# A change to a kernel

A Trainium2 kernel in raw Bass. Each change is traced through the code before it is run; then its result is given, and at the end why.

## The inputs

From the reference program:

~~~python
kernel_name = 'mk_gnn_resnorm_d1_gnn_r32_179265'
_drawn_inputs = setup_inputs
def setup_inputs(seed: int=0):
    np.random.seed(seed)
    _w = jnp.asarray
    def _rec_inputs():
        import jax
        import jax.numpy as jnp
        _gk = jax.random.key(seed)
        x = -0.0003713 + 1 * jax.random.normal(jax.random.fold_in(_gk, 1), (3125, 128), jnp.float32)
        src = jax.random.randint(jax.random.fold_in(_gk, 2), (50000,), 0, 3125, jnp.int32)
        dst = jax.random.randint(jax.random.fold_in(_gk, 3), (50000,), 0, 3125, jnp.int32)
        _o = jnp.argsort(dst, stable=True)
        src = src[_o]
        dst = dst[_o]
        return (x, src, dst)
    x, src, dst = _rec_inputs()
    def _L0_gnn_setup():
        import jax, jax.numpy as jnp
        import numpy as np
        N_NODES = 3125
        N_EDGES = 18750
        H = 128
        NUM_STEPS = 5
        key = jax.random.key(seed)
        ks = jax.random.split(key, 8)
        s = 0.05
        return {'x': jax.random.normal(ks[0], (N_NODES, H), dtype=jnp.float32), 'edge_index': jax.random.randint(ks[1], (2, N_EDGES), 0, N_NODES, dtype=jnp.int64), 'W_msg': jax.random.normal(ks[2], (H, H), dtype=jnp.float32) * s, 'b_msg': jax.random.normal(ks[3], (H,), dtype=jnp.float32) * s, 'W_ih': jax.random.normal(ks[4], (3 * H, H), dtype=jnp.float32) * s, 'W_hh': jax.random.normal(ks[5], (3 * H, H), dtype=jnp.float32) * s, 'b_ih': jax.random.normal(ks[6], (3 * H,), dtype=jnp.float32) * s, 'b_hh': jax.random.normal(ks[7], (3 * H,), dtype=jnp.float32) * s}
    _L0_gnn_all = _L0_gnn_setup()
    _L0_gnn_in = {k: v for k, v in _L0_gnn_all.items() if k in ('W_msg', 'b_msg', 'W_ih', 'W_hh', 'b_ih', 'b_hh')}
    del _L0_gnn_all
    return {'x': x, 'src': src, 'dst': dst, 'L0_gnn_W_msg': _L0_gnn_in['W_msg'], 'L0_gnn_b_msg': _L0_gnn_in['b_msg'], 'L0_gnn_W_ih': _L0_gnn_in['W_ih'], 'L0_gnn_W_hh': _L0_gnn_in['W_hh'], 'L0_gnn_b_ih': _L0_gnn_in['b_ih'], 'L0_gnn_b_hh': _L0_gnn_in['b_hh']}
def setup_inputs(seed=0):
    import zlib
    import numpy as np
    out = dict(_drawn_inputs(seed))
    spreads = {}
    factors = {}
    for name, (base, spread) in spreads.items():
        noise = np.random.default_rng([zlib.crc32(name.encode()), seed]).standard_normal(out[name].shape)
        drawn = base * np.exp(spread * noise) if base else spread * noise
        out[name] = jnp.asarray(drawn.astype(out[name].dtype))
    for name, factor in factors.items():
        out[name] = (out[name] * factor).astype(out[name].dtype)
    return out
~~~

## The kernel

This version passes the check below. Parts that the changes do not touch are left out, as marked.

~~~python
from contextlib import ExitStack
import concourse.bass as bass
from concourse import mybir
ALU = mybir.AluOpType
ACT = mybir.ActivationFunctionType
F32 = mybir.dt.float32
F32R = mybir.dt.float32r
F16 = mybir.dt.float16
BF16 = mybir.dt.bfloat16
I32 = mybir.dt.int32
U16 = mybir.dt.uint16
P = 128
H = 128
STEPS = 5
EPS = 1e-5
ROUND = 1.5 * 2.0 ** 23
GROUP = 16
RANGES = P // GROUP
WIN = 384
CHUNKS = WIN // P
REPEAT = 128
BANKS = 8
BANK = 512
PAIR = 2
LAG = 2
COUNT_BANKS = (6, 7)
RING = 3
SLOTS = 4
MIXED_SLOTS = 5
LINE = 32
R_BANK, Z_BANK, IN_BANK, HN_BANK = 0, 1, 2, 7
AGG_BANKS = (4, 5)
MSG_BANKS = (3, 6)
MIXED_BANK = 6
LEGS = (("upper", 0), ("lower", 0), ("upper", 1), ("mixed", 3), ("upper", 2), ("lower", 1), ("lower", 2))
ORDER = (0, 1, 2, 3, 4, 5, 6, 12, 7, 8, 9, 10, 11)
EARLY = 8
def gnn_kernel(nc, x, src, dst, w_msg, b_msg, w_ih, w_hh, b_ih, b_hh, out):
    N = x.shape[0]
    E = src.shape[0]
    KT = -(-N // P)
    GT = P // GROUP
    TAIL = N - (KT - 1) * P
    GLAST = -(-TAIL // GROUP)
    KLAST = GLAST * GROUP
    NG = (KT - 1) * GT + GLAST
    SETS = 2
    GS = NG // SETS
    RB = NG * GROUP // RANGES
    HB = RB // 2
    NP = RANGES * RB
    WORDS = NP // 2
    DR = 125
    DW = E // DR
    UNITS = -(-KT // 2)
    RW = 2 * WORDS // len(LEGS)
    BLOCKS = WORDS // RW
    REST = WORDS - BLOCKS * RW
    assert GS * SETS == NG and NP == NG * GROUP and NP >= N and DR * DW == E and 2 * REST == RW <= BANK
    assert (KT - 1) % 2 == 0 and 2 * BLOCKS == COUNT_BANKS[0] and 2 * KLAST == P and WIN > 2 * REPEAT
    with ExitStack() as ctx:
        def sb(name, shape, dt):
            return ctx.enter_context(nc.sbuf_tensor(name, shape, dt))
        def sem(name):
            return ctx.enter_context(nc.semaphore(name))
        def lines(size):
            return -(-size // LINE) * LINE
        TILE = WORDS * 4
        AT_PARTS = KT * TILE
        AT_S = AT_PARTS + KT * 2 * H * 4
        STAGE = 2 * GT * HB * 4
        ARENA = lines(nc.sbuf_base)
        def at(name, shape, dt, offset):
            return nc.alloc_sbuf_tensor_at(name, shape, dt, offset=ARENA + offset)
        top = [AT_S]
        def following(name, shape, dt):
            size = 2 if dt in (F16, BF16, U16) else 4
            for n in shape[1:]:
                size *= n
            tensor = at(name, shape, dt, top[0])
            top[0] += lines(size)
            return tensor
        A = at("A", [P, KT, WORDS], F32R, 0)
# ... lines 84 to 88 left out
        parts = at("parts", [P, KT, 2, H], F32R, AT_PARTS)
        parts_f32 = parts[:, :, :, :].rearrange("p k t h -> p (k t h)").bitcast(F32).rearrange(
            "p (k t h) -> p k t h", k=KT, t=2)
# ... lines 92 to 112 left out
        def work(name, n):
            tensor = at(name, [P, n], F32, where[0])
            where[0] += lines(n * 4)
            return tensor[:, :]
# ... lines 117 to 122 left out
        x_nodes = at("x_nodes", [P, KT, H], F32, 0)
        w_raw = at("w_raw", [P, 7, P], F32, KT * H * 4)
        edge_at = [lines(KT * H * 4 + 7 * P * 4)]
        def prep(name, n, dt):
            tensor = at(name, [P, n], dt, edge_at[0])
            edge_at[0] += lines(n * 4)
            return tensor[:, :]
        dst_rows = prep("dst_rows", DW, I32)
        below = prep("below", NG, F32)
        thr_row = prep("thr_row", NG, F32)
        row_of = prep("row_of", SETS * DW, I32).rearrange("p (s w) -> p s w", s=SETS)
        win_dst = prep("win_dst", SETS * WIN, I32).rearrange("p (s w) -> p s w", s=SETS)
        win_src = prep("win_src", SETS * WIN, I32).rearrange("p (s w) -> p s w", s=SETS)
        key = prep("key", SETS * WIN, F32).rearrange("p (s w) -> p s w", s=SETS)
        valid = prep("valid", SETS * WIN, F32).rearrange("p (s w) -> p s w", s=SETS)
        rng = prep("rng", SETS * WIN, F32).rearrange("p (s w) -> p s w", s=SETS)
        rowin = prep("rowin", SETS * WIN, F32).rearrange("p (s w) -> p s w", s=SETS)
        place_c, place_q, word_side = prep("place_c", WIN, I32), prep("place_q", WIN, I32), prep("word_side", WIN, F32)
        def gen(name, n, dt=F32):
            return prep(name, n, dt)
        g_msg = gen("g_msg", KT * H).rearrange("p (k h) -> p k h", k=KT)
        g_agg, g_iota, g_hot = gen("g_agg", NP), gen("g_iota", NP), gen("g_hot", NP)
        g_src, g_c, g_q = gen("g_src", DW, I32), gen("g_c", DW, I32), gen("g_q", DW, I32)
        g_row, g_last, g_edge, g_zero = gen("g_row", DW), gen("g_last", DW), gen("g_edge", H), gen("g_zero", P)
        g_index, g_idle = gen("g_index", 1, I32), gen("g_idle", 2)
        assert edge_at[0] <= (KT - 2) * TILE
        final = at("final", [P, KT, WORDS], F32, 0)
        y = final[:, :, 0:H]
        res = final[:, :, H:2 * H]
        stats = final[:, :, 2 * H:2 * H + 6]
        mv = final[:, :, 2 * H + 8:2 * H + 10]
# ... lines 154 to 156 left out
        arena = sb("arena", [P, (top[0] + ARENA - nc.sbuf_base + LINE) // 4], F32)
        hT = sb("hT", [P, NP], F32)
        ident = sb("ident", [P, P], F32)
        wT = sb("wT", [P, 7, P], F32)
        bmsg = sb("bmsg", [P, H], F32)
        small = sb("small", [P, 32], F32)
        assert arena is not None
        PS = ctx.enter_context(nc.psum_tensor("PS", [P, BANKS, BANK], F32))
# ... lines 165 to 170 left out
        before = small[0:GS, 13:15]
# ... lines 172 to 179 left out
        def span(flat, b):
            kind, i = LEGS[b]
            if kind == "mixed":
                return flat.rearrange("p (s w) -> p s w", s=2)[:, :, BLOCKS * RW:WORDS]
            lo = (WORDS if kind == "lower" else 0) + i * RW
            return flat[:, lo:lo + RW]
        def like(flat, b):
            return flat.rearrange("p (s w) -> p s w", s=2) if LEGS[b][0] == "mixed" else flat
        def leg_of(p):
            side, w = divmod(p, WORDS)
            return LEGS.index(("mixed", BLOCKS) if w >= BLOCKS * RW else (("upper", "lower")[side], w // RW))
        def updates_for(lo, hi):
            return 1 + max(leg_of(p) for p in range(lo, min(hi, NP)))
        dst_in, x_in, w_in, b_in = (sem(n) for n in ("dst_in", "x_in", "w_in", "b_in"))
# ... lines 194 to 205 left out
        h_ready, msg_made, msg32_ready, high_ready, parts_ready = (
            sem(n) for n in ("h_ready", "msg_made", "msg32_ready", "high_ready", "parts_ready"))
# ... lines 208 to 222 left out
        messages = nc.dram_tensor("messages", (N, H), F32, kind="Internal").ap()
        MU = -(-KT // 4)
        def by_place(nodes, tiles):
            whole = nodes[0:(KT - 1) * P, :].rearrange("(k q c) h -> q c k h", q=GT, c=GROUP)
            pairs = [(whole[q], tiles[q:P:GT, 0:KT - 1, :]) for q in range(GT)]
            for q in range(-(-TAIL // GROUP)):
                n = min(GROUP, TAIL - q * GROUP)
                first_node = (KT - 1) * P + q * GROUP
                pairs.append((nodes[first_node:first_node + n, :], tiles[q:q + GLAST * (n - 1) + 1:GLAST, KT - 1, :]))
            return pairs
        dst_2d = dst.rearrange("(a b) -> a b", b=DW)
        src_2d = src.rearrange("(a b) -> a b", b=DW)
        MOVES = GT + -(-TAIL // GROUP)
        def width(u):
            return min(2, KT - 2 * u)
        def groups(k):
            return GT if k < KT - 1 else GLAST
        def stores(k):
            return 16 * RANGES * (k // 2 + 1)
        def unit_needs(i):
            u = ORDER[i]
            return updates_for(2 * P * u, 2 * P * (u + 1))
        IN_FIRST = {2: (0,), 4: (1, 2), 6: (3, 4)}
        AT_PIECE = {6: (8, 9), 7: (10,), 8: (11,), 9: (12,)}
        AT_PIECE_FIRST = {1: (5,), 2: (6,), 3: (7,), 6: (8, 9), 7: (10,), 8: (11,), 9: (12,)}
        def late_units(t):
            return range(5 if t == 1 else EARLY, UNITS)
        PIECES = UNITS
        EXPANDED = tuple(b for b in range(len(LEGS)) if LEGS[b][0] != "upper")
        def piece(t, b, e):
            return ((t - 1) * len(EXPANDED) + EXPANDED.index(b)) * PIECES + e
        def slot_free(t, b, e):
            order, e_before = divmod(piece(t, b, e) - SLOTS, PIECES)
            if e_before == PIECES - 1:
                return agg_made, order // len(EXPANDED) * len(LEGS) + EXPANDED[order % len(EXPANDED)] + 1
            return ring_used, order * (PIECES - 1) + e_before + 1
        def tiles_of(e):
            return slice(2 * ORDER[e], 2 * ORDER[e] + width(ORDER[e]))
        def piece_out(t, b, e, lo=0, hi=RW):
            return ring[:, piece(t, b, e) % SLOTS, 0:width(ORDER[e]), lo:hi]
        QUADS = -(-KT // 4)
        IN_LEG = {4: (0,), 6: (1, 2)}
        AFTER = (3, 6, 4, 5)
        TURNS = (0, 1, 2) + AFTER
        def quad(g):
            return range(4 * g, min(4 * g + 4, KT)), (KLAST if 4 * g == KT - 1 else P)
        RES_ORDER = tuple(k for g in TURNS for k in quad(g)[0])
        LEAVING = tuple(k for k in RES_ORDER[4:] if k < KT - 1)
        def leave(k):
            return out[k * P:(k + 1) * P, :].rearrange("(q c) h -> c q h", q=GT, c=GROUP), res[:, k, :]
        def msg32(t, i):
            buffer = msg32_first[:, :, :, :] if t == 0 else msg32_later
            return buffer[:, (t * UNITS + i) % 2, :, :]
        def msg_bank(t, i):
            return MSG_BANKS[(t * UNITS + i) % 2]
        block = ctx.enter_context(nc.Block())
        @block.sync
        def _(sp):
            sp.dma_start(dst_rows[0:DR, :], dst_2d).then_inc(dst_in, 16)
            sp.wait_ge(tail_zeroed, 1)
            for nodes, places in by_place(x, x_nodes):
                sp.dma_start(places, nodes).then_inc(x_in, 16)
            sp.wait_ge(flag_set, 1)
            fast = sp.value_load(flag, min_val=0, max_val=1)
            with sp.If(fast == 1):
                for k in range(KT - 1):
                    sp.wait_ge(count_kept, GT * (k + 1))
                    for r in range(RANGES):
                        sp.dma_start(A_words[:, k, r * HB:(r + 1) * HB],
                                     stage[r * GROUP:(r + 1) * GROUP, k % 2, :, :]).then_inc(stored[k % 2], 16)
                sp.wait_ge(count_kept, NG)
                sp.wait_ge(spread_used, (KT - LAG) * BLOCKS)
                for r in range(RANGES):
                    sp.dma_start(A_words[0:KLAST, KT - 1, r * HB:(r + 1) * HB],
                                 stage[r * GROUP:(r + 1) * GROUP, 0, 0:GLAST, :]).then_inc(stored[0], 16)
                sp.wait_ge(stored[0], stores(KT - 1))
                sp.dma_start(A_words[KLAST:P, KT - 1, :], A_words[0:KLAST, KT - 1, :]).then_inc(doubled, 16)
                sp.wait_ge(agg_made, (STEPS - 2) * len(LEGS) + 2)
                sp.wait_ge(y_zeroed, 1)
                for nodes, places in by_place(x, y):
                    sp.dma_start(places, nodes).then_inc(x2_in, 16)
            with sp.Else():
                sp.dma_start(g_src[0:DR, :], src_2d).then_inc(gs_src_in, 16)
                with sp.Fori(0, STEPS) as t:
                    sp.wait_ge(gs_msg_kept, t * MU + (MU + 1))
                    for nodes, places in by_place(messages, g_msg):
                        sp.dma_start(nodes, places).then_inc(gs_msg_stored, 16)
                sp.wait_ge(gs_msg_stored, 16 * MOVES * STEPS + 16)
                sp.wait_ge(gs_gates_made, STEPS * RANGES)
                sp.wait_ge(y_zeroed, 1)
                for nodes, places in by_place(x, y):
                    sp.dma_start(places, nodes).then_inc(x2_in, 16)
            tiles, _ = quad(0)
            sp.wait_ge(res_made, len(tiles))
            whole = out[0:len(tiles) * P, :].rearrange("(k q c) h -> q c k h", q=GT, c=GROUP)
            for q in range(GT):
                sp.dma_start(whole[q], res[q:P:GT, 0:len(tiles), :]).then_inc(out_stored, 16)
            for k in LEAVING[0::2]:
                sp.wait_ge(res_made, RES_ORDER.index(k) + 1)
                sp.dma_start(*leave(k)).then_inc(out_stored, 16)
            sp.wait_ge(out_stored, 16 * (GT + len(LEAVING[0::2])))
        @block.gpsimd
        def _(pool):
            nc.gpsimd.memset(x_nodes[:, KT - 1, :], 0.0).then_inc(tail_zeroed, 1)
            nc.gpsimd.iota(thr_row[0:DR, :], pattern=[[GROUP, NG]], base=0, channel_multiplier=0,
                           allow_small_or_imprecise_dtypes=True)
            nc.gpsimd.iota(thr_part, pattern=[[GROUP * GS, SETS]], base=0, channel_multiplier=GROUP,
                           allow_small_or_imprecise_dtypes=True)
            nc.gpsimd.memset(ones, 1.0).then_inc(consts_made, 1)
            nc.gpsimd.memset(ident[:, :], 0.0).then_inc(zeroed, 1)
            pool.wait_ge(zeroed, 1)
            nc.gpsimd.affine_select(out=ident[:, :], in_=ident[:, :], compare_op=ALU.not_equal, fill=1.0,
                                    base=0, pattern=[[-1, P]], channel_multiplier=1).then_inc(consts_made, 1)
            nc.gpsimd.iota(iota_row, pattern=[[1, RB]], base=0, channel_multiplier=0,
                           allow_small_or_imprecise_dtypes=True)
            nc.gpsimd.iota(iota_key.rearrange("p m c -> p (m c)"), pattern=[[1, P], [0, PAIR * CHUNKS]], base=1,
                           channel_multiplier=0, allow_small_or_imprecise_dtypes=True)
            nc.gpsimd.memset(eps, EPS).then_inc(consts_made, 1)
            pool.wait_ge(rows_set, 1)
            for s in range(SETS):
                nc.gpsimd.indirect_dma_start(
                    out=row_of[0:GS, s, :], out_offset=None, in_=dst_2d,
                    in_offset=bass.IndirectOffsetOnAxis(ap=row_i[:, s:s + 1], axis=0)).then_inc(rows_in, 16)
            pool.wait_ge(starts_set, 1)
            for s in range(SETS):
                for data, to in ((dst_2d, win_dst), (src_2d, win_src)):
                    nc.gpsimd.indirect_dma_start(
                        out=to[0:GS, s, :], out_offset=None, in_=data,
                        in_offset=bass.IndirectOffsetOnAxis(ap=start_i[:, s:s + 1], axis=1)).then_inc(windows_in[s], 16)
            pool.wait_ge(flag_set, 1)
            fast = pool.value_load(flag, min_val=0, max_val=1)
            with pool.If(fast == 1):
                pool.wait_ge(counted, NG)
                for k in range(KT - 1):
                    if k == KT - 2:
                        pool.wait_ge(stored[k % 2], stores(k))
                    if k >= MIXED_SLOTS:
                        pool.wait_ge(mixed_used, k - MIXED_SLOTS + 1)
                    nc.gpsimd.tensor_copy(mixed[:, k % MIXED_SLOTS, REST:RW], A_low[:, k, BLOCKS * RW:WORDS]).then_inc(mixed_low, 1)
                k = KT - 1
                pool.wait_ge(stored[0], stores(k))
                pool.wait_ge(mixed_used, k - MIXED_SLOTS + 1)
                nc.gpsimd.tensor_copy(mixed[0:KLAST, k % MIXED_SLOTS, REST:RW],
                                      A_low[0:KLAST, k, BLOCKS * RW:WORDS]).then_inc(mixed_low, 1)
                pool.wait_ge(n_made, len(LEGS))
                pool.wait_ge(doubled, 16)
                for t in range(1, STEPS):
                    for b in EXPANDED:
                        for e in range(PIECES):
                            if t == STEPS - 1 and LEGS[b][0] == "mixed" and e == SLOTS:
                                pool.wait_ge(agg_made, (STEPS - 2) * len(LEGS) + 2)
                                nc.gpsimd.memset(y[:, KT - 1, :], 0.0).then_inc(y_zeroed, 1)
                            if piece(t, b, e) >= SLOTS:
                                pool.wait_ge(*slot_free(t, b, e))
                            lo = LEGS[b][1] * RW
                            if LEGS[b][0] == "mixed":
                                nc.gpsimd.tensor_copy(piece_out(t, b, e, REST, RW), A_low[:, tiles_of(e), lo:WORDS]).then_inc(ring_made, 1)
                            else:
                                nc.gpsimd.tensor_copy(piece_out(t, b, e), A_low[:, tiles_of(e), lo:lo + RW]).then_inc(ring_made, 1)
            with pool.Else():
                nc.gpsimd.iota(g_iota, pattern=[[1, NP]], base=0, channel_multiplier=0,
                               allow_small_or_imprecise_dtypes=True)
                nc.gpsimd.memset(g_zero, 0.0).then_inc(gs_consts, 1)
                def hold_wait(n):
                    pool.wait_ge(gs_idle, n)
                    nc.gpsimd.tensor_tensor(g_idle[:, 1:2], g_idle[:, 0:1], g_idle[:, 0:1], ALU.add).then_inc(gs_idle, 1)
                nc.gpsimd.memset(g_idle[:, 0:1], 0.0).then_inc(gs_idle, 1)
                with pool.Fori(0, STEPS) as t:
                    pool.wait_ge(gs_msg_stored, t * (16 * MOVES) + (16 * MOVES + 16))
                    hold_wait(t * (DW + 1) + 1)
                    with pool.Fori(0, DW) as e:
                        pool.wait_ge(gs_index, t * DW + (e + 1))
                        hold_wait(t * (DW + 1) + (e + 2))
                        nc.gpsimd.indirect_dma_start(
                            out=g_edge[0:DR, :], out_offset=None, in_=messages,
                            in_offset=bass.IndirectOffsetOnAxis(ap=g_index[0:DR, :], axis=0)).then_inc(gs_edges_in, 16)
                pool.wait_ge(gs_edges_in, 16 * DW * STEPS)
                pool.wait_ge(gs_gates_made, STEPS * RANGES)
                nc.gpsimd.memset(y[:, KT - 1, :], 0.0).then_inc(y_zeroed, 1)
            pool.wait_ge(res_made, RES_ORDER.index(KT - 1) + 1)
            for nodes, places in by_place(out, res)[GT:]:
                pool.dma_start(nodes, places).then_inc(tail_stored, 16)
            pool.wait_ge(tail_stored, 16 * (MOVES - GT))
        @block.tensor
        def _(pe):
            def message(t, i):
                u = ORDER[i]
                n_before = t * UNITS + i
                if t > 0:
                    pe.wait_ge(h_ready, (t - 1) * len(LEGS) + unit_needs(i))
                if n_before >= 2:
                    pe.wait_ge(msg32_ready, n_before - 1)
                for k in range(2 * u, 2 * u + width(u)):
                    for side in range(2 if k == KT - 1 else 1):
                        n = KLAST if k == KT - 1 else P
                        mm = pe.matmul(PS[side * n:(side + 1) * n, msg_bank(t, i), k % 2 * H:(k % 2 + 1) * H],
                                       hT[:, k * P:k * P + n], wT[:, 6, :], start=True, stop=True)
                mm.then_inc(msg_made, 1)
            def turn_back(g):
                tiles, n = quad(g)
                place = TURNS.index(g)
                if place >= 2:
                    pe.wait_ge(y_made, place - 1)
                for k in tiles:
                    mm = pe.transpose(PS[0:n, MSG_BANKS[place % 2], (k % 4) * P:(k % 4 + 1) * P],
                                      hT[:, k * P:k * P + n], ident[:, :])
                mm.then_inc(out_turned, 1)
            pe.wait_ge(consts_made, 1)
            pe.wait_ge(below_made, 1)
            for s in range(SETS):
                mm = pe.matmul(PS[0:GS, 0, s:s + 1], below[0:DR, s * GS:(s + 1) * GS], ones[0:DR, :],
                               start=True, stop=True)
            mm.then_inc(rows_counted, 1)
            pe.wait_ge(consts_made, 3)
            pe.wait_ge(w_in, 48)
            for g in range(7):
                mm = pe.transpose(PS[:, 6 + g // 4, (g % 4) * P:(g % 4 + 1) * P], w_raw[:, g, :], ident[:, :])
            mm.then_inc(w_turned, 1)
            pe.wait_ge(x_in, 16 * MOVES)
            for k in range(KT):
                b = k // 4
                if k % 4 == 0 and b >= 2:
                    pe.wait_ge(x_kept, b - 1)
                n = KLAST if k == KT - 1 else P
                mm = pe.transpose(PS[:, 4 + b % 2, (k % 4) * P:(k % 4) * P + n], x_nodes[0:n, k, :], ident[0:n, 0:n])
                if k % 4 == 3 or k == KT - 1:
                    mm.then_inc(x_turned, 1)
            pe.wait_ge(w_kept, 1)
            pe.wait_ge(x_kept, -(-KT // 4))
            for u in range(len(MSG_BANKS)):
                message(0, u)
            for s in range(SETS):
                pe.wait_ge(keys_made, s + 1)
                for a, t in enumerate((key, rowin)):
                    for c in range(CHUNKS):
                        mm = pe.transpose(PS[:, (0, 1, 4, 5)[2 * s + a], c * GS:(c + 1) * GS],
                                          t[0:GS, s, c * P:(c + 1) * P], ident[0:GS, 0:GS])
                mm.then_inc(keys_turned, 1)
            pe.wait_ge(matched_made, 1)
            for s in range(SETS):
                mm = pe.matmul(PS[0:1, 7, 0:1], matched[:, s:s + 1], ones[0:GS, :], start=(s == 0), stop=(s == 1))
            mm.then_inc(matched_summed, 1)
            for u in range(len(MSG_BANKS), UNITS):
                message(0, u)
            pe.wait_ge(flag_set, 1)
            fast = pe.value_load(flag, min_val=0, max_val=1)
            with pe.If(fast == 1):
                def count(g):
                    pe.wait_ge(hots_ready, g + 1)
                    if g >= 2:
                        pe.wait_ge(count_kept, g - 1)
                    for c in range(CHUNKS):
                        mm = pe.matmul(PS[:, COUNT_BANKS[g % 2], 0:RB], hot_key[:, g // PAIR % 2, :, g % PAIR * CHUNKS + c],
                                       hot_row[:, g % RING, c, :], start=(c == 0), stop=(c == CHUNKS - 1))
                    mm.then_inc(counted, 1)
                def both_parts(k, bank, moving, start=False, stop=False):
                    n = KLAST if k == KT - 1 else P
                    for part in range(2):
                        mm = pe.matmul(PS[:, bank, 0:RW], parts[0:n, k, part, :], moving[0:n],
                                       start=start and part == 0, stop=stop and part == 1, skip_group_check=True)
                    return mm
                def upper(k, j, stop=False):
                    return both_parts(k, j, A[:, k, j * RW:(j + 1) * RW], start=k == 0, stop=stop)
                def lower(k, j, buffer, stop=False):
                    return both_parts(k, BLOCKS + j, buffer[:, j, :], start=k == 0, stop=stop)
                def lower_now(k, j):
                    pe.wait_ge(spread_made, k * BLOCKS + j + 1)
                    lower(k, j, spread).then_inc(spread_used, 1)
                def mixed_now(k):
                    pe.wait_ge(mixed_low, k + 1)
                    pe.wait_ge(mixed_high, k + 1)
                    return both_parts(k, MIXED_BANK, mixed[:, k % MIXED_SLOTS, :], start=k == 0, stop=k == KT - 1)
                pe.wait_ge(parts_ready, UNITS)
                for k in range(KT):
                    for q in range(groups(k)):
# ... lines 498 to 523 left out
                for j in range(BLOCKS):
                    upper(KT - 1, j, stop=True).then_inc(first_made, 1)
                for j in range(BLOCKS):
                    pe.wait_ge(last_made, j + 1)
                    lower(KT - 1, j, spread_last, stop=True).then_inc(first_made, 1)
                mixed_now(KT - 1).then_inc(first_made, 1)
                def gates(t, b, units=()):
# ... lines 531 to 545 left out
                    for g, bank in enumerate((R_BANK, Z_BANK)):
                        pe.matmul(like(PS[:, bank, 0:RW], b), wT[:, 3 + g, :], hb, start=True, stop=False)
                        mm = pe.matmul(like(PS[:, bank, 0:RW], b), wT[:, g, :], gb, start=False, stop=True)
                    mm.then_inc(rz_made, 1)
                    for i in units:
                        message(t + 1, i)
                    if done:
                        pe.wait_ge(pre_ready, done)
                    pe.matmul(like(PS[:, HN_BANK, 0:RW], b), wT[:, 5, :], hb, start=True, stop=True)
                    pe.matmul(like(PS[:, IN_BANK, 0:RW], b), wT[:, 2, :], gb, start=True, stop=True).then_inc(n_made, 1)
                for b in range(len(LEGS)):
                    gates(0, b, IN_FIRST.get(b, ()))
                def product(t, b, e):
# ... lines 559 to 571 left out
                    if e == PIECES - 1:
                        mm.then_inc(agg_made, 1)
                    elif kind != "upper":
                        mm.then_inc(ring_used, 1)
                def step(t):
                    last = t == STEPS - 1
                    for b in range(len(LEGS)):
# ... lines 579 to 581 left out
                        for e in range(PIECES):
                            if b == 0:
                                for i in (AT_PIECE_FIRST if t == 1 else AT_PIECE).get(e, ()):
                                    message(t, i)
                                pe.wait_ge(parts_ready, t * UNITS + e + 1)
                            if b > 0 and e == PIECES // 2:
                                gates(t, b - 1)
# ... lines 589 to 602 left out
            with pe.Else():
                pe.wait_ge(gs_consts, 1)
                pe.wait_ge(h_ready, RANGES)
                with pe.Fori(0, STEPS) as t:
                    pe.wait_ge(h_ready, t * RANGES + RANGES)
                    for u in range(MU):
                        pe.wait_ge(gs_msg_kept, t * MU + (u + 1))
                        for k in range(4 * u, min(4 * u + 4, KT)):
                            n = KLAST if k == KT - 1 else P
                            mm = pe.matmul(PS[0:n, 0, (k % 4) * H:(k % 4 + 1) * H], hT[:, k * P:k * P + n], wT[:, 6, :],
                                           start=True, stop=True)
                        mm.then_inc(gs_msg_made, 1)
                    pe.wait_ge(gs_msg_kept, t * MU + (MU + 1))
                    for r in range(RANGES):
                        pe.matmul(PS[:, r, 0:RB], g_zero, g_iota[:, 0:RB], start=True, stop=False, skip_group_check=True)
                    with pe.Fori(0, DW) as e:
                        pe.wait_ge(gs_edges_in, t * (16 * DW) + e * 16 + 16)
                        pe.wait_ge(gs_hot, t * DW + (e + 1))
                        for r in range(RANGES):
                            mm = pe.matmul(PS[:, r, 0:RB], g_edge[0:DR, :], g_hot[0:DR, r * RB:(r + 1) * RB],
                                           start=False, stop=False, skip_group_check=True)
                        mm.then_inc(gs_used, 1)
                    for r in range(RANGES):
                        mm = pe.matmul(PS[:, r, 0:RB], g_zero, g_iota[:, 0:RB], start=False, stop=True,
                                       skip_group_check=True)
                    mm.then_inc(gs_summed, 1)
                    pe.wait_ge(gs_agg_kept, t + 1)
                    for b in range(RANGES):
# ... lines 631 to 635 left out
                        pe.matmul(PS[:, 4, 0:RB], wT[:, 5, :], hb, start=True, stop=True)
                        pe.matmul(PS[:, 5, 0:RB], wT[:, 2, :], gb, start=True, stop=True).then_inc(gs_gates_made, 1)
                pe.wait_ge(h_ready, STEPS * RANGES + RANGES)
                for g in TURNS:
                    turn_back(g)
        @block.scalar
        def _(act):
# ... lines 643 to 645 left out
            act.dma_start(bmsg[:, :], bass.AP(tensor=b_msg.tensor, offset=b_msg.offset,
                                              ap=[[0, P], [1, H]])).then_inc(b_in, 16)
            with nc.allow_non_contiguous_dma(reason="biases to partitions, 384 numbers each"):
                act.dma_start(bih, b_ih.rearrange("(g p) -> p g", p=P)).then_inc(b_in, 16)
                act.dma_start(bhh, b_hh.rearrange("(g p) -> p g", p=P)).then_inc(b_in, 16)
            act.wait_ge(w_turned, 1)
            nc.scalar.activation(wT[:, 0:4, :], PS[:, 6, :].rearrange("p (g h) -> p g h", g=4), ACT.Copy)
            nc.scalar.activation(wT[:, 4:7, :], PS[:, 7, 0:3 * P].rearrange("p (g h) -> p g h", g=3),
                                 ACT.Copy).then_inc(w_kept, 1)
            for b in range(-(-KT // 4)):
                n = min(4 * P, NP - 4 * b * P)
                act.wait_ge(x_turned, b + 1)
                nc.scalar.activation(hT[:, 4 * b * P:4 * b * P + n], PS[:, 4 + b % 2, 0:n],
                                     ACT.Copy).then_inc(x_kept, 1)
            def high_part(t, i):
                u = ORDER[i]
                act.wait_ge(msg32_ready, t * UNITS + i + 1)
                if width(u) == 2:
                    nc.scalar.activation(parts[:, 2 * u:2 * u + 2, 0, :], msg32(t, i), ACT.Copy).then_inc(high_ready, 1)
                else:
                    nc.scalar.activation(parts[0:KLAST, KT - 1, 0, :], msg32(t, i)[0:KLAST, 0, :], ACT.Copy)
                    nc.scalar.activation(parts[KLAST:P, KT - 1, 1, :], msg32(t, i)[KLAST:P, 0, :],
                                         ACT.Copy).then_inc(high_ready, 1)
            def deviation(quads):
                for g in quads:
                    tiles, n = quad(g)
                    a, z = tiles[0], tiles[-1] + 1
                    act.wait_ge(quad_made, TURNS.index(g) + 1)
                    last = nc.scalar.activation(std[0:n, a:z, 0], mv[0:n, a:z, 1], ACT.Sqrt, bias=eps[0:n, :])
                    last.then_inc(std_made, 1)
            def keep_slots(s):
                act.wait_ge(keys_turned, s + 1)
                nc.scalar.activation(
                    keyT[:, s * GS * CHUNKS:(s + 1) * GS * CHUNKS].rearrange("p (g c) -> p c g", c=CHUNKS),
                    PS[:, (0, 4)[s], 0:CHUNKS * GS].rearrange("p (c g) -> p c g", c=CHUNKS),
                    ACT.Copy).then_inc(slots_kept, 1)
                nc.scalar.activation(
                    rowT[s][:, :].rearrange("p (g c) -> p c g", c=CHUNKS),
                    PS[:, (1, 5)[s], 0:CHUNKS * GS].rearrange("p (c g) -> p c g", c=CHUNKS),
                    ACT.Copy).then_inc(slots_kept, 1)
            keep_slots(0)
            keep_slots(1)
            for i in range(UNITS):
                high_part(0, i)
            act.wait_ge(consts_made, 3)
            act.wait_ge(flag_set, 1)
            fast = act.value_load(flag, min_val=0, max_val=1)
            with act.If(fast == 1):
                def keep_count(k, q):
                    g = k * GT + q
                    act.wait_ge(counted, g + 1)
                    nc.scalar.activation(stage_high[:, k % 2, q, :], PS[:, COUNT_BANKS[g % 2], 0:HB], ACT.Copy)
                    nc.scalar.activation(stage_low[:, k % 2, q, :], PS[:, COUNT_BANKS[g % 2], HB:RB],
                                         ACT.Copy).then_inc(count_kept, 1)
                def spread_block(k, j):
                    if k:
                        act.wait_ge(spread_used, (k - 1) * BLOCKS + j + 1)
                    nc.scalar.activation(spread[:, j, :], A_low[:, k, j * RW:(j + 1) * RW],
                                         ACT.Copy).then_inc(spread_made, 1)
                for k in range(KT):
                    if k >= LAG:
# ... lines 707 to 713 left out
                for j in range(BLOCKS):
                    nc.scalar.activation(spread_last[0:KLAST, j, :], A_low[0:KLAST, KT - 1, j * RW:(j + 1) * RW],
                                         ACT.Copy).then_inc(last_made, 1)
                for bank in (0, 2, 3, 5):
                    act.wait_ge(first_made, bank + 1)
                    lo = bank * RW if bank < BLOCKS else WORDS + (bank - BLOCKS) * RW
                    nc.scalar.activation(first[:, lo:lo + RW], PS[:, bank, 0:RW], ACT.Copy).then_inc(kept_by_act, 1)
                def keep_agg(t, b):
                    done = (t - 1) * len(LEGS) + b
                    act.wait_ge(agg_made, done + 1)
                    act.wait_ge(n_made, done + len(LEGS))
                    nc.scalar.activation(agg, PS[:, AGG_BANKS[(t * len(LEGS) + b) % 2], 0:RW], ACT.Copy).then_inc(agg_kept, 1)
                def sigmoids(t, b):
                    done = t * len(LEGS) + b
                    act.wait_ge(rz_made, done + 1)
                    if done:
                        act.wait_ge(n_half, done)
                    nc.scalar.activation(gate_r, PS[:, R_BANK, 0:RW], ACT.Sigmoid, bias=brz[:, 0:1])
                    if done >= 2:
                        act.wait_ge(zd_made, done - 1)
                    nc.scalar.activation(gate_z[done % 2], PS[:, Z_BANK, 0:RW], ACT.Sigmoid, bias=brz[:, 1:2]).then_inc(rz_ready, 1)
                def candidate(t, b):
                    done = t * len(LEGS) + b
                    act.wait_ge(pre_ready, done + 1)
                    if done:
                        act.wait_ge(h_ready, done)
                    nc.scalar.activation(cand, pre_n, ACT.Tanh, bias=bih[:, 2:3]).then_inc(cand_ready, 1)
# ... lines 741 to 782 left out
        def _(dve):
            order = [0]
            def link(ins):
                order[0] += 1
                ins.then_inc(prep_chain, 1)
                dve.wait_ge(prep_chain, order[0])
            dve.wait_ge(dst_in, 16)
            link(nc.vector.tensor_copy(first_dst, dst_rows[0:DR, 0:1]))
            def message(t, i):
                w = width(ORDER[i])
                n_before = t * UNITS + i
                dve.wait_ge(msg_made, n_before + 1)
                if n_before >= 2:
                    dve.wait_ge(parts_ready, n_before - 1)
                nc.vector.tensor_tensor(msg32(t, i)[:, 0:w, :],
                                        PS[:, msg_bank(t, i), 0:w * H].rearrange("p (k h) -> p k h", k=w),
                                        bmsg[:, :].unsqueeze(1).to_broadcast([P, w, H]),
                                        ALU.add).then_inc(msg32_ready, 1)
            def low_part(t, i):
                u = ORDER[i]
                dve.wait_ge(high_ready, t * UNITS + i + 1)
                if width(u) == 2:
                    nc.vector.tensor_tensor(parts[:, 2 * u:2 * u + 2, 1, :], msg32(t, i),
                                            parts_f32[:, 2 * u:2 * u + 2, 0, :], ALU.subtract).then_inc(parts_ready, 1)
                    return
                if t == 0:
                    nc.vector.tensor_tensor(parts[0:KLAST, KT - 1, 1, :], msg32(t, i)[0:KLAST, 0, :],
                                            parts_f32[0:KLAST, KT - 1, 0, :], ALU.subtract)
                nc.vector.tensor_tensor(parts[KLAST:P, KT - 1, 0, :], msg32(t, i)[KLAST:P, 0, :],
                                        parts_f32[KLAST:P, KT - 1, 1, :], ALU.subtract).then_inc(parts_ready, 1)
            def both(t, units):
                for i in units:
                    if i == units[0]:
                        message(t, i)
                    if i < units[-1]:
                        message(t, i + 1)
                    low_part(t, i)
            def statistics(g):
                tiles, n = quad(g)
                a, z = tiles[0], tiles[-1] + 1
# ... lines 823 to 836 left out
            def norm(quads):
                for g in quads:
                    tiles, n = quad(g)
                    a, z = tiles[0], tiles[-1] + 1
                    dve.wait_ge(std_made, TURNS.index(g) + 1)
                    nc.vector.reciprocal(rstd[0:n, a:z, 0], std[0:n, a:z, 0]).then_inc(rstd_made, 1)
                for g in quads:
                    tiles, n = quad(g)
                    dve.wait_ge(rstd_made, TURNS.index(g) + 1)
                    for k in tiles:
                        nc.vector.tensor_scalar(res[0:n, k, :], y[0:n, k, :], mv[0:n, k, 0:1], rstd[0:n, k, 0:1],
                                                ALU.subtract, ALU.mult).then_inc(res_made, 1)
            dve.wait_ge(consts_made, 1)
            nc.vector.tensor_scalar(below[0:DR, :], thr_row[0:DR, :], first_dst, None, ALU.is_gt).then_inc(below_made, 1)
            dve.wait_ge(rows_counted, 1)
            link(nc.vector.tensor_scalar(row_f, PS[0:GS, 0, 0:SETS], -1.0, 0.0, ALU.add, ALU.max))
            nc.vector.tensor_copy(row_i, row_f).then_inc(rows_set, 1)
            dve.wait_ge(b_in, 48)
            nc.vector.tensor_tensor(brz, bih[:, 0:2], bhh[:, 0:2], ALU.add)
            dve.wait_ge(rows_in, 32)
# ... lines 857 to 864 left out
            for s in range(SETS):
# ... lines 866 to 880 left out
                link(nc.vector.scalar_tensor_tensor(out=w, in0=v2, scalar=-float(GT - GLAST), in1=w, op0=ALU.mult,
                                                    op1=ALU.add))
                link(nc.vector.tensor_scalar(side, w, float(WORDS), None, ALU.is_ge))
                link(nc.vector.scalar_tensor_tensor(out=w, in0=side, scalar=-float(WORDS), in1=w, op0=ALU.mult, op1=ALU.add))
                link(nc.vector.tensor_scalar(a, w, -(HB - 1) / 2, 1.0 / HB, ALU.add, ALU.mult))
                link(nc.vector.tensor_scalar(a, a, ROUND, None, ALU.add))
                link(nc.vector.tensor_scalar(a, a, ROUND, None, ALU.subtract))
                link(nc.vector.scalar_tensor_tensor(out=w, in0=a, scalar=-float(HB), in1=w, op0=ALU.mult, op1=ALU.add))
                link(nc.vector.scalar_tensor_tensor(out=w, in0=side, scalar=float(HB), in1=w, op0=ALU.mult, op1=ALU.add))
                link(nc.vector.scalar_tensor_tensor(out=k, in0=a, scalar=float(GROUP), in1=k, op0=ALU.mult, op1=ALU.add))
                last = nc.vector.scalar_tensor_tensor(out=k, in0=k, scalar=1.0, in1=v, op0=ALU.add, op1=ALU.mult)
                last.then_inc(keys_made, 1)
                dve.wait_ge(keys_made, s + 1)
            for s in range(SETS):
                link(nc.vector.scalar_tensor_tensor(out=rng[0:GS, s, 0:WIN - REPEAT], in0=win_dst[0:GS, s, REPEAT:WIN],
                                                    scalar=0.0, in1=win_dst[0:GS, s, 0:WIN - REPEAT], op0=ALU.add,
                                                    op1=ALU.is_equal, accum_out=repeats[:, s:s + 1]))
            nc.vector.tensor_tensor(matched, matched, repeats, ALU.subtract).then_inc(matched_made, 1)
            both(0, range(UNITS // 2))
            dve.wait_ge(matched_summed, 1)
            nc.vector.tensor_scalar(flag, PS[0:1, 7, 0:1], float(E), None, ALU.is_equal).then_inc(flag_set, 1)
            both(0, range(UNITS // 2, UNITS))
            dve.wait_ge(slots_kept, 2 * SETS)
            dve.wait_ge(x_kept, -(-KT // 4))
            dve.wait_ge(consts_made, 3)
            dve.wait_ge(flag_set, 1)
            fast = dve.value_load(flag, min_val=0, max_val=1)
            with dve.If(fast == 1):
                def one_hots(g):
                    if g >= RING:
                        dve.wait_ge(counted, g - RING + 1)
                    if g % PAIR == 0:
                        nc.vector.tensor_tensor(
                            hot_key[:, g // PAIR % 2, :, :], iota_key,
# ... lines 915 to 943 left out
                def before_tanh(t, b):
                    done = t * len(LEGS) + b
                    dve.wait_ge(n_made, done + 1)
                    dve.wait_ge(rz_ready, done + 1)
                    if done:
                        dve.wait_ge(h_ready, done)
                    nc.vector.scalar_tensor_tensor(out=pre_n, in0=PS[:, HN_BANK, 0:RW], scalar=bhh[:, 2:3], in1=gate_r,
                                                   op0=ALU.add, op1=ALU.mult).then_inc(n_half, 1)
                    dve.wait_ge(n_half, done + 1)
                    nc.vector.tensor_tensor(pre_n, PS[:, IN_BANK, 0:RW], pre_n, ALU.add).then_inc(pre_ready, 1)
                def less_cand(t, b):
                    dve.wait_ge(cand_ready, t * len(LEGS) + b + 1)
                    nc.vector.tensor_tensor(like(diff, b), span(hT[:, :], b), like(cand, b), ALU.subtract).then_inc(d_made, 1)
                def times_z(t, b):
                    done = t * len(LEGS) + b
                    dve.wait_ge(d_made, done + 1)
                    nc.vector.tensor_tensor(diff, gate_z[done % 2], diff, ALU.mult).then_inc(zd_made, 1)
                def new_h(t, b):
                    dve.wait_ge(zd_made, t * len(LEGS) + b + 1)
                    nc.vector.tensor_tensor(span(hT[:, :], b), like(cand, b), like(diff, b), ALU.add).then_inc(h_ready, 1)
                def after_tanh(t, b):
                    less_cand(t, b)
                    times_z(t, b)
                    new_h(t, b)
                def expand_high(t, b, pieces):
                    for e in pieces:
                        dve.wait_ge(*slot_free(t, b, e))
                        nc.vector.tensor_copy(piece_out(t, b, e, 0, REST),
                                              A_high[:, tiles_of(e), BLOCKS * RW:WORDS]).then_inc(ring_high, 1)
# ... lines 973 to 1020 left out
            with dve.Else():
# ... lines 1022 to 1041 left out
                with dve.Fori(0, STEPS) as t:
# ... lines 1043 to 1057 left out
                    for b in range(RANGES):
# ... lines 1059 to 1065 left out
                        dve.wait_ge(gs_cand_ready, c + (b + 1))
                        nc.vector.tensor_tensor(diff[:, 0:RB], hb, cand[:, 0:RB], ALU.subtract).then_inc(gs_d_made, 1)
                        dve.wait_ge(gs_d_made, c + (b + 1))
                        nc.vector.tensor_tensor(diff[:, 0:RB], gate_z[0][:, 0:RB], diff[:, 0:RB], ALU.mult).then_inc(gs_zd_made, 1)
# ... lines 1070 to 1074 left out
_INS = ['x', 'src', 'dst', 'L0_gnn_W_msg', 'L0_gnn_b_msg', 'L0_gnn_W_ih', 'L0_gnn_W_hh', 'L0_gnn_b_ih', 'L0_gnn_b_hh']
def kernel(**inputs):
# ... lines 1077 to 1082 left out
    for name in _INS:
        a = _np.ascontiguousarray(inputs[name])
        arrays[f"in_{name}"] = a
        args.append(nc.dram_tensor(f"in_{name}", a.shape, _mybir.dt.from_np(a.dtype), kind="ExternalInput").ap())
    args.append(nc.dram_tensor("out", inputs['x'].shape, _mybir.dt.float32, kind="ExternalOutput").ap())
# ... lines 1088 to 1091 left out
~~~

## The check

Each version is built for the chip and then run in the instruction-level simulator with its race detector on. The run must end, and the outputs must be finite and agree with the reference within bounds. A version can fail by a data race, a semaphore race, a deadlock, NaN or inf, wrong values, a read of memory that it has not written, or a refusal by the build. The simulator fills memory that was never written with NaN and refuses most reads of bytes that still belong to an earlier tile.

## Change 1, to the kernel above

~~~diff
--- before.py
+++ after.py
@@ -138,6 +138,8 @@
         rng = prep("rng", SETS * WIN, F32).rearrange("p (s w) -> p s w", s=SETS)
         rowin = prep("rowin", SETS * WIN, F32).rearrange("p (s w) -> p s w", s=SETS)
         place_c, place_q, word_side = prep("place_c", WIN, I32), prep("place_q", WIN, I32), prep("word_side", WIN, F32)
+        ones_row = at("ones_row", [1, P], F32, edge_at[0])
+        edge_at[0] += lines(P * 4)
         def gen(name, n, dt=F32):
             return prep(name, n, dt)
         g_msg = gen("g_msg", KT * H).rearrange("p (k h) -> p k h", k=KT)
@@ -329,6 +331,7 @@
             nc.gpsimd.iota(thr_part, pattern=[[GROUP * GS, SETS]], base=0, channel_multiplier=GROUP,
                            allow_small_or_imprecise_dtypes=True)
             nc.gpsimd.memset(ones, 1.0).then_inc(consts_made, 1)
+            nc.gpsimd.memset(ones_row[:, :], 1.0)
             nc.gpsimd.memset(ident[:, :], 0.0).then_inc(zeroed, 1)
             pool.wait_ge(zeroed, 1)
             nc.gpsimd.affine_select(out=ident[:, :], in_=ident[:, :], compare_op=ALU.not_equal, fill=1.0,
@@ -349,6 +352,10 @@
                     nc.gpsimd.indirect_dma_start(
                         out=to[0:GS, s, :], out_offset=None, in_=data,
                         in_offset=bass.IndirectOffsetOnAxis(ap=start_i[:, s:s + 1], axis=1)).then_inc(windows_in[s], 16)
+            for u in range(UNITS - 1):
+                pool.wait_ge(msg32_ready, u + 1)
+                nc.gpsimd.tensor_tensor(parts[:, 2 * u:2 * u + 2, 1, :], msg32(0, u),
+                                        parts_f32[:, 2 * u:2 * u + 2, 0, :], ALU.subtract).then_inc(parts_ready, 1)
             pool.wait_ge(flag_set, 1)
             fast = pool.value_load(flag, min_val=0, max_val=1)
             with pool.If(fast == 1):
@@ -406,7 +413,7 @@
         @block.tensor
         def _(pe):
             def message(t, i):
-                u = ORDER[i]
+                u = ORDER[i] if t else i
                 n_before = t * UNITS + i
                 if t > 0:
                     pe.wait_ge(h_ready, (t - 1) * len(LEGS) + unit_needs(i))
@@ -415,8 +422,10 @@
                 for k in range(2 * u, 2 * u + width(u)):
                     for side in range(2 if k == KT - 1 else 1):
                         n = KLAST if k == KT - 1 else P
-                        mm = pe.matmul(PS[side * n:(side + 1) * n, msg_bank(t, i), k % 2 * H:(k % 2 + 1) * H],
-                                       hT[:, k * P:k * P + n], wT[:, 6, :], start=True, stop=True)
+                        to = PS[side * n:(side + 1) * n, msg_bank(t, i), k % 2 * H:(k % 2 + 1) * H]
+                        mm = pe.matmul(to, hT[:, k * P:k * P + n], wT[:, 6, :], start=True, stop=t > 0)
+                        if t == 0:
+                            mm = pe.matmul(to, ones_row[:, 0:n], bmsg[0:1, :], start=False, stop=True)
                 mm.then_inc(msg_made, 1)
             def turn_back(g):
                 tiles, n = quad(g)
@@ -449,8 +458,9 @@
                     mm.then_inc(x_turned, 1)
             pe.wait_ge(w_kept, 1)
             pe.wait_ge(x_kept, -(-KT // 4))
-            for u in range(len(MSG_BANKS)):
-                message(0, u)
+            pe.wait_ge(b_in, 48)
+            for i in range(UNITS):
+                message(0, i)
             for s in range(SETS):
                 pe.wait_ge(keys_made, s + 1)
                 for a, t in enumerate((key, rowin)):
@@ -462,8 +472,6 @@
             for s in range(SETS):
                 mm = pe.matmul(PS[0:1, 7, 0:1], matched[:, s:s + 1], ones[0:GS, :], start=(s == 0), stop=(s == 1))
             mm.then_inc(matched_summed, 1)
-            for u in range(len(MSG_BANKS), UNITS):
-                message(0, u)
             pe.wait_ge(flag_set, 1)
             fast = pe.value_load(flag, min_val=0, max_val=1)
             with pe.If(fast == 1):
@@ -683,10 +691,21 @@
                     rowT[s][:, :].rearrange("p (g c) -> p c g", c=CHUNKS),
                     PS[:, (1, 5)[s], 0:CHUNKS * GS].rearrange("p (c g) -> p c g", c=CHUNKS),
                     ACT.Copy).then_inc(slots_kept, 1)
+            def first_message(i):
+                u = i
+                n, w = (P, 2) if width(u) == 2 else (KLAST, 1)
+                act.wait_ge(msg_made, i + 1)
+                made = PS[:, msg_bank(0, i), 0:w * H].rearrange("p (k h) -> p k h", k=w)
+                nc.scalar.activation(parts[0:n, 2 * u:2 * u + w, 0, :], made[0:n], ACT.Copy)
+                if n < P:
+                    nc.scalar.activation(parts[n:P, 2 * u:2 * u + w, 1, :], made[n:P], ACT.Copy)
+                if i >= 2:
+                    act.wait_ge(parts_ready, i - 1)
+                nc.scalar.activation(msg32(0, i)[:, 0:w, :], made, ACT.Copy).then_inc(msg32_ready, 1)
+            for i in range(UNITS):
+                first_message(i)
             keep_slots(0)
             keep_slots(1)
-            for i in range(UNITS):
-                high_part(0, i)
             act.wait_ge(consts_made, 3)
             act.wait_ge(flag_set, 1)
             fast = act.value_load(flag, min_val=0, max_val=1)
@@ -800,14 +819,11 @@
                                         ALU.add).then_inc(msg32_ready, 1)
             def low_part(t, i):
                 u = ORDER[i]
-                dve.wait_ge(high_ready, t * UNITS + i + 1)
+                dve.wait_ge(high_ready, (t - 1) * UNITS + i + 1)
                 if width(u) == 2:
                     nc.vector.tensor_tensor(parts[:, 2 * u:2 * u + 2, 1, :], msg32(t, i),
                                             parts_f32[:, 2 * u:2 * u + 2, 0, :], ALU.subtract).then_inc(parts_ready, 1)
                     return
-                if t == 0:
-                    nc.vector.tensor_tensor(parts[0:KLAST, KT - 1, 1, :], msg32(t, i)[0:KLAST, 0, :],
-                                            parts_f32[0:KLAST, KT - 1, 0, :], ALU.subtract)
                 nc.vector.tensor_tensor(parts[KLAST:P, KT - 1, 0, :], msg32(t, i)[KLAST:P, 0, :],
                                         parts_f32[KLAST:P, KT - 1, 1, :], ALU.subtract).then_inc(parts_ready, 1)
             def both(t, units):
@@ -896,10 +912,13 @@
                                                     scalar=0.0, in1=win_dst[0:GS, s, 0:WIN - REPEAT], op0=ALU.add,
                                                     op1=ALU.is_equal, accum_out=repeats[:, s:s + 1]))
             nc.vector.tensor_tensor(matched, matched, repeats, ALU.subtract).then_inc(matched_made, 1)
-            both(0, range(UNITS // 2))
+            dve.wait_ge(msg32_ready, UNITS)
+            nc.vector.tensor_tensor(parts[0:KLAST, KT - 1, 1, :], msg32(0, UNITS - 1)[0:KLAST, 0, :],
+                                    parts_f32[0:KLAST, KT - 1, 0, :], ALU.subtract)
+            nc.vector.tensor_tensor(parts[KLAST:P, KT - 1, 0, :], msg32(0, UNITS - 1)[KLAST:P, 0, :],
+                                    parts_f32[KLAST:P, KT - 1, 1, :], ALU.subtract).then_inc(parts_ready, 1)
             dve.wait_ge(matched_summed, 1)
             nc.vector.tensor_scalar(flag, PS[0:1, 7, 0:1], float(E), None, ALU.is_equal).then_inc(flag_set, 1)
-            both(0, range(UNITS // 2, UNITS))
             dve.wait_ge(slots_kept, 2 * SETS)
             dve.wait_ge(x_kept, -(-KT // 4))
             dve.wait_ge(consts_made, 3)
~~~

### Trace

1. The hunks, in order.
   - Arena: `ones_row` `[1, P]` F32 is placed at `edge_at[0]`, so the later `g_*` buffers move by 512 bytes.
   - Pool: a memset of `ones_row`; then a loop of 12 subtractions that wait on `msg32_ready`, read `msg32(0, u)` and `parts` high, write `parts` low and increment `parts_ready`.
   - PE `message`: at t=0 `u = i`, and a K=1 matmul adds the bias in banks 3 and 6. A wait `b_in >= 48` is added, and all 13 messages move before the key transposes.
   - ACT: `first_message` writes `parts` high and `msg32`, increments `msg32_ready`, and comes before `keep_slots`. The t=0 `high_part` calls go.
   - DVE: `low_part` has a new `high_ready` base and loses its t=0 branch. Both `both(0, ...)` calls go, and two subtractions for the last unit replace them with one `parts_ready` increment.

2. Constants: KT=25, TAIL=53, GLAST=4, KLAST=64, NG=196, GS=98, RB=392, NP=3136, WORDS=1568, RW=448, UNITS=13, DW=400. Unit 12 holds only tile 24.

3. Does the new line fit under `edge_at[0] <= (KT - 2) * TILE`? TILE is 6272, so the limit is 144256. The preps before it end at 16384+1600+800+800+3200+18432+4608 = 45824. `ones_row` occupies 45824 to 46336. With g_msg 12800, three of 12544, three of 1600, two of 1600, 512, 512, 32 and 32, the end is 105856. The assert holds.

4. Who overwrites `ones_row`, and when? Its bytes lie in A's tile 7. The stores into A follow `count_kept`, hence `counted`, which PE produces after all its t=0 messages. The fallback branch starts after `flag_set`, which follows PE's `matched_summed`, also after the messages. The reads end before the stores into A or the fallback branch start.

5. Is the memset seen by PE? It has no increment. It stands between `memset(ones)` and the `ident` memset; PE waits for `consts_made >= 3`, whose third increment is on the full-partition `eps` memset. The row is on partition 0, served by core 0. The Trainium skill's GPSIMD page says consecutive Pool instructions are no barrier between different cores, but each core takes its share in order and completion needs all eight. Core 0 has therefore finished the row when the third increment arrives.

6. Is the bias arithmetic right? `lhsT = ones_row[:, 0:n]` is [1,n] and the moving operand `bmsg[0:1, :]` is [1,128], both F32 in SBUF. The product puts b on each of n rows. For tile 24, n=64, and the two sides write partitions 0:64 and 64:128. `b_in >= 48` covers all three bias DMAs, `bmsg` among them.

7. Do the accumulation flags lose a sum? For unit 0 the sequence is: tile 0 start into columns 0:128, bias accumulates; tile 1 start into 128:256, bias accumulates. The second start clears the bank's bits, as the skill's PSUM page states, but tile 0's group is already complete and its data stay. In unit 12 the sides lie in different quadrants. Each group runs whole before the next, so nothing is overwritten. PE keeps both writes in program order, and row strip 0 is shared with the full-height matmul.

8. Bank reuse. Message 2 writes bank 3 and waits for `msg32_ready >= 1`; message 7 (bank 6) waits for 6; message 12 (bank 3) waits for 11. ACT reads a bank for `parts` first and for `msg32` last, with the increment on the last. ACT is FIFO, so both reads are over. Initial use of bank 6 follows `w_kept`. Banks 4 and 5 for the key transposes follow `x_kept >= 7`, and bank 0 follows `keys_made`, after DVE's read of the row count. Count banks 6 and 7 come after `parts_ready >= 13`.

9. `msg32` buffers. ACT at i=2 rewrites buffer 0 after `parts_ready >= 1`, when Pool has finished u=0. At i=7 it waits for 6, u=5 done. At i=12 it waits for 11, u=10 done. Pool at u waits for `msg32_ready >= u+1`, which also orders ACT's earlier `parts` high write. Buffer 0 for i=12 is read only by DVE, after `msg32_ready >= 13`.

10. Can DVE's increment of `parts_ready` satisfy a wait meant for Pool's? DVE increments only after `msg32_ready >= 13`, which ACT gives after its last wait (`>= 11`) has passed. PE waits for 13, the sum of 12 and 1, so whichever lands last, both engines are finished. DVE's `message(1, 0)` waits for only 12, but first for `msg_made >= 14`; that PE message follows h_ready from step 0, after PE's wait for 13. All thirteen are then known to be in. ACT's and DVE's increments of `msg32_ready` are ordered by the same chain.

11. Is there a cycle? PE messages need ACT; ACT needs Pool's subtractions; Pool must first pass `rows_set` and `starts_set`. `rows_set` needs `rows_counted`, issued by PE before any message, and the printed Pool work for `rows_in` comes before. The starts come from DVE in lines partly left out; the printed neighbours take only `b_in` and `rows_in`. DVE reaches `keys_made` and `matched_made` without the messages, then waits for `msg32_ready >= 13`, which needs nothing further from DVE. PE then does the transposes and `matched_summed`, DVE sets the flag. `keep_slots` comes after ACT's messages and DVE waits for it only after the flag. No cycle in the printed lines.

12. `high_ready`: ACT gives none at t=0 now. At t=1, i=0 the DVE wait is (1-1)*13+0+1 = 1, matching the first `high_part`. At t=4, i=12 it is 52 = 4*13. A `high_ready` wait in the omitted lines would matter, but none is printed.

13. Values. In unit 12, `parts[0:64, 24, 0]` and `parts[64:128, 24, 1]` get the high part; DVE writes `parts[0:64, 24, 1]` and `parts[64:128, 24, 0]` as the remainder. Every slot the old t=0 code wrote is written. Units 0 to 11 cover tiles 0 to 23. The order of units at t=0 is natural in PE, ACT and Pool alike, and ORDER still governs t≥1. The high part is now rounded from PSUM, the same number as `msg32`.

14. Could the earlier ACT writes hit live bytes? `parts` and `msg32` are now written during DVE's key phase. The printed key arrays are all preps, ending below 144256, while `parts` starts at 156800. The address of `msg32_first` is left out and stays unjudged.

15. Legality: the Pool operands are SBUF only, and both inputs start at partition 0. ACT reads PSUM and writes 4-byte SBUF elements. The DVE subtractions have both inputs in the same quadrant.

16. The riskiest access is the shared `parts_ready` count, closed by `dve.wait_ge(msg32_ready, UNITS)` together with PE's wait for `UNITS`. No fault follows from the printed lines; what remains is the placement of `msg32_first` and unseen waits. The forecast is a pass.

Verdict before the run: it passes the check (chance of passing: 80 in 100).

### Result

The version passed the check.

## Why change 1 passed

A near version failed with a data race:

~~~text
RaceCondition: Serialization hazard (Pool instruction with Q7 core 4 reading SBUF partitions 64-79 then Pool instruction with Q7 core 0 reading SBUF partitions 64-79): the earlier instruction completes at semaphore $113 >= 32 and engine Pool has only waited for $113 >= 0 when the current instruction issues; two Q7 cores both reading, or both writing, the same 16 SBUF partitions at the same time can corrupt data and hang the Pool engine (seen on trn2 hardware). Make the Pool engine wait for the earlier instruction's completion before it issues the current one.
Earlier instruction:
[cut]
~~~

From that version to this one (the hunks that bear on the fault; 2 others are left out):

~~~diff
--- before.py
+++ after.py
@@ -353,16 +353,8 @@
                         out=to[0:GS, s, :], out_offset=None, in_=data,
                         in_offset=bass.IndirectOffsetOnAxis(ap=start_i[:, s:s + 1], axis=1)).then_inc(windows_in[s], 16)
-            for i in range(UNITS):
-                u = ORDER[i]
-                pool.wait_ge(msg32_ready, i + 1)
-                if width(u) == 2:
-                    nc.gpsimd.tensor_tensor(parts[:, 2 * u:2 * u + 2, 1, :], msg32(0, i),
-                                            parts_f32[:, 2 * u:2 * u + 2, 0, :], ALU.subtract).then_inc(parts_ready, 1)
-                    continue
-                pool.wait_ge(parts_ready, i)
-                nc.gpsimd.tensor_tensor(parts[0:KLAST, KT - 1, 1, :], msg32(0, i)[0:KLAST, 0, :],
-                                        parts_f32[0:KLAST, KT - 1, 0, :], ALU.subtract)
-                nc.gpsimd.tensor_tensor(parts[KLAST:P, KT - 1, 0, :], msg32(0, i)[KLAST:P, 0, :],
-                                        parts_f32[KLAST:P, KT - 1, 1, :], ALU.subtract).then_inc(parts_ready, 1)
+            for u in range(UNITS - 1):
+                pool.wait_ge(msg32_ready, u + 1)
+                nc.gpsimd.tensor_tensor(parts[:, 2 * u:2 * u + 2, 1, :], msg32(0, u),
+                                        parts_f32[:, 2 * u:2 * u + 2, 0, :], ALU.subtract).then_inc(parts_ready, 1)
             pool.wait_ge(flag_set, 1)
             fast = pool.value_load(flag, min_val=0, max_val=1)
@@ -921,4 +913,9 @@
                                                     op1=ALU.is_equal, accum_out=repeats[:, s:s + 1]))
             nc.vector.tensor_tensor(matched, matched, repeats, ALU.subtract).then_inc(matched_made, 1)
+            dve.wait_ge(msg32_ready, UNITS)
+            nc.vector.tensor_tensor(parts[0:KLAST, KT - 1, 1, :], msg32(0, UNITS - 1)[0:KLAST, 0, :],
+                                    parts_f32[0:KLAST, KT - 1, 0, :], ALU.subtract)
+            nc.vector.tensor_tensor(parts[KLAST:P, KT - 1, 0, :], msg32(0, UNITS - 1)[KLAST:P, 0, :],
+                                    parts_f32[KLAST:P, KT - 1, 1, :], ALU.subtract).then_inc(parts_ready, 1)
             dve.wait_ge(matched_summed, 1)
             nc.vector.tensor_scalar(flag, PS[0:1, 7, 0:1], float(E), None, ALU.is_equal).then_inc(flag_set, 1)
~~~

The place most likely to break is the last unit's upper half. In the near version Pool itself subtracted on `parts[KLAST:P, KT - 1, 0, :]`, an operand starting at partition 64. By the message, Q7 cores are counted from the operand's start, so core 0 then reads partitions 64-79, which core 4 reads in an operand starting at 0.

The near version's `pool.wait_ge(parts_ready, i)`, 7 for the single-tile unit, covered the earlier subtractions but not the earlier instruction that the message names. The message gives completion at `$113 >= 32`, and Pool had waited for 0. A count of 32 fits two DMA increments of 16, so the earlier instruction is likely one of the `indirect_dma_start` calls. Their `rows_in` and `windows_in` semaphores are never waited for by Pool in the printed code. Which call it was is not shown.

The passing version keeps `for u in range(UNITS - 1)` on Pool, where every subtraction starts at partition 0, so core 4 alone keeps 64-79. Both halves of unit 12 are now on DVE after `dve.wait_ge(msg32_ready, UNITS)`, which orders ACT's high parts and `msg32` before them. PE's wait for `UNITS` increments of `parts_ready` counts Pool's 12 and DVE's one.

The deciding rule, two cores both reading, or both writing, the same 16 partitions without a wait, comes from the message, which reports it seen on trn2.

The trace in hindsight. The forecast was right. Steps 9 to 11 carry the ordering: buffer reuse, the 12 + 1 count and no cycle in printed lines.

Step 15 records the decisive fact, "both inputs start at partition 0", but only as operand legality; it never tests which core serves which partitions after the unwaited indirect DMAs.

Step 16 ranks the shared `parts_ready` count as the riskiest access. The ordering it gives for that count holds, but the near run failed elsewhere, on a Pool operand starting at partition 64, which this version does not have.

The byte totals and semaphore counts recompute correctly. Step 5's "full-partition `eps` memset" rests on a left-out shape, step 11 partly on left-out DVE lines. The pass settles for the simulator the doubts over `msg32_first` in step 14 and unseen `high_ready` waits in step 12.

To carry over. When work moves onto Pool, compare the start partition of each new operand with every earlier Pool instruction not yet waited for, indirect DMAs included; a start at partition 64 puts core 0 on partitions that core 4 serves from a start of 0.
